# A change to a kernel

A Trainium2 kernel in raw Bass. Each change is traced through the code before it is run; then its result is given, and at the end why.

## The inputs

From the reference program:

~~~python
kernel_name = 'mk_seq_preln_d4_jaxref_r8_fb8ea1'
~~~

The reference program's inputs, by name, type and shape:

~~~text
L0_attn_x: float32 [4, 1024, 128]
L0_attn_W_Q: float32 [128, 128]
L0_attn_W_K: float32 [128, 128]
L0_attn_W_V: float32 [128, 128]
L0_attn_W_O: float32 [128, 128]
L0_ffn_w_gate: float32 [128, 8]
L0_ffn_w_expert: float32 [128, 128]
L0_ffn_b_expert: float32 [128]
L1_attn_qkv_w: float32 [3072, 128]
L1_attn_z_w: float32 [1024, 128]
L1_attn_b_w: float32 [8, 128]
L1_attn_a_w: float32 [8, 128]
L1_attn_conv_w: float32 [3072, 1, 4]
L1_attn_dt_bias: float32 [8]
L1_attn_A_log: float32 [8]
L1_attn_norm_w: float32 [128]
L1_attn_out_w: float32 [128, 1024]
L1_ffn_Wqkv: float32 [6, 128, 3072]
L1_ffn_q_scale: float32 [6, 64]
L1_ffn_k_scale: float32 [6, 64]
L1_ffn_Wo: float32 [6, 1024, 128]
L1_ffn_ln_g: float32 [6, 128]
L1_ffn_ln_b: float32 [6, 128]
L1_ffn_W1: float32 [6, 128, 682]
L1_ffn_b1: float32 [6, 682]
L1_ffn_W2: float32 [6, 341, 128]
L1_ffn_b2: float32 [6, 128]
L2_ffn_gate_w: float32 [8, 128]
L2_ffn_w1: float32 [8, 256, 128]
L2_ffn_w2: float32 [8, 128, 256]
L2_ffn_w3: float32 [8, 256, 128]
L3_attn_Wq: float32 [128, 128]
L3_attn_Wk: float32 [128, 128]
L3_attn_Wv: float32 [128, 128]
L3_attn_Wb: float32 [128, 4]
L3_attn_conv_q_w: float32 [128, 4]
L3_attn_conv_k_w: float32 [128, 4]
L3_attn_conv_v_w: float32 [128, 4]
L3_attn_local_w: float32 [128, 7]
L3_attn_mid_w: float32 [128, 25]
L3_attn_r_w1: float32 [184, 368]
L3_attn_r_b1: float32 [368]
L3_attn_r_w2: float32 [368, 16]
L3_attn_r_b2: float32 [16]
L3_attn_mix_w: float32 [4, 32]
L3_attn_onorm_w: float32 [32]
L3_attn_Wo: float32 [128, 128]
L3_ffn_router_w: float32 [8, 128]
L3_ffn_router_b: float32 [8]
L3_ffn_expert_w: float32 [8, 128, 128]
L3_ffn_expert_b: float32 [8, 128]
~~~

## The kernel

This version passes the check below. Parts that the changes do not touch are left out, as marked.

~~~python
from contextlib import ExitStack
import numpy as np
import concourse.bass as bass
from concourse import mybir
F32 = mybir.dt.float32
U32 = mybir.dt.uint32
ACT = mybir.ActivationFunctionType
ALU = mybir.AluOpType
AX = mybir.AxisListType
ds = bass.ds
P = 128
BATCH = 4
BLOCKS = 8
TILES = BATCH * BLOCKS
SEQ = BLOCKS * P
# ... lines 16 to 26 left out
    def sb(self, name, shape, dt=F32):
        return self.ctx.enter_context(self.nc.sbuf_tensor(f"{self.name}_{name}", shape, dt))
# ... lines 29 to 41 left out
class Constants:
    def __init__(self, table):
        self.all = table
        (self.ident, self.ones, self.upto, self.after, self.strict, self.neg_upper,
# ... lines 46 to 58 left out
def spread(ap, n):
    return ap.unsqueeze(2).broadcast_to([ap.shape[0], ap.shape[1], n])
# ... lines 61 to 71 left out
def layernorm_stage(nc, X, XN, XNT, c):
    NGROUPS = TILES // LN_GROUP
    with Stage(nc, f"ln{nc.next_id()}") as st:
# ... lines 75 to 79 left out
        with nc.Block(no_gpsimd_drain=True) as block:
            @block.vector
            def _(v):
                def measure(g):
# ... lines 84 to 91 left out
                    r = slice(g * LN_GROUP, (g + 1) * LN_GROUP)
                    v.tensor_scalar(var[:, r], mv[:, r, 1], LN_EPS, None, ALU.add).then_inc(s["var_ready"], 1)
                def normalize(g):
                    r = slice(g * LN_GROUP, (g + 1) * LN_GROUP)
# ... lines 96 to 110 left out
            def _(a):
                for g in range(NGROUPS):
                    r = slice(g * LN_GROUP, (g + 1) * LN_GROUP)
# ... lines 114 to 149 left out
            @block.vector
            def _(v):
                for n, (dst, src) in enumerate(pairs):
                    a, b = src.shape
                    v.wait_ge(s["turned_ready"], n + 1)
                    v.tensor_copy(dst, turned[0:b, n % 4, 0:a]).then_inc(s["copied"], 1)
                v.wait_ge(s["copied"], len(pairs))
        st.end_step()
HEADS0 = 16
HD0 = P // HEADS0
HG = 4
ROWS = P // HG
NGRP = HEADS0 // HG
# ... lines 163 to 173 stand in the diff
        self.slot_a, self.slot_v, self.ring_a, self.ring_v = [], [], [], []
        for n in range(4):
            self.add_slot(("qkv", 0, n), "av")
        self.add_slot(("q", 0), "a")
        self.add_slot(("k", 0), "a")
# ... lines 179 to 207 stand in the diff
        self.slot[key] = len(self.slot_a)
        self.slot_a.append((self.slot_a[-1] if self.slot_a else 0) + ("a" in readers))
        self.slot_v.append((self.slot_v[-1] if self.slot_v else 0) + ("v" in readers))
    def add_ring(self, key, reader):
        self.ring[key] = len(self.ring_a)
        self.ring_a.append((self.ring_a[-1] if self.ring_a else 0) + (reader == "a"))
        self.ring_v.append((self.ring_v[-1] if self.ring_v else 0) + (reader == "v"))
    def ring_read_a(self, key):
        return self.ring_a[self.ring[key]]
    def ring_read_v(self, key):
        return self.ring_v[self.ring[key]]
    def slot_read_a(self, key):
        return self.slot_a[self.slot[key]]
    def slot_read_v(self, key):
        return self.slot_v[self.slot[key]]
WEIGH_HEADS = ((2, 3), (0, 1))
def l0_attention_stage(nc, X, XN, XNT, c, W_Q, W_K, W_V, W_O, alibi):
    with Stage(nc, "a0") as outer:
# ... lines 226 to 228 left out
        Qtok = outer.sb("Qtok", [P, 2, BLOCKS, HEADS0, ROWS])
        Ktok = XN.rearrange("p t (h r) -> p (t h) r", r=ROWS).rearrange("p (t h) r -> p t h r", h=HEADS0)
        Vaug = outer.sb("Vaug", [P, 2, BLOCKS, HEADS0, ROWS])
        slopes = outer.sb("slopes", [P, BLOCKS, HEADS0])
        pv = outer.ps("pv")
        with Stage(nc, "a0c") as st:
            s = st.sems("loaded q_zeroed zeroed")
            with nc.Block(no_gpsimd_drain=True) as block:
# ... lines 237 to 240 left out
                def _(g):
                    g.memset(Qtok[:], 0.0).then_inc(s["q_zeroed"], 1)
                    g.wait_ge(s["q_zeroed"], 1)
                    g.memset(Qtok[:, :, :, :, SLOPE_ROW:SLOPE_ROW + 1], 1.0).then_inc(s["q_zeroed"], 1)
                    g.memset(Qtok[:, :, :, :, MAX_ROW:MAX_ROW + 1], HEADROOM).then_inc(s["q_zeroed"], 1)
                    g.wait_ge(s["q_zeroed"], 3)
                @block.vector
                def _(v):
                    v.memset(Ktok, 0.0)
                    v.memset(Vaug[:], 0.0)
                    v.memset(pv[:], 0.0)
                    v.tensor_scalar(WT[:, 0, :], WT[:, 0, :], HD0 ** -0.5, None, ALU.mult).then_inc(s["zeroed"], 1)
                    v.wait_ge(s["zeroed"], 1)
                    v.memset(Ktok[:, :, :, MAX_ROW:MAX_ROW + 1], 1.0)
                    v.memset(Vaug[:, :, :, :, HD0:HD0 + 1], 1.0)
                    v.wait_ge(s["loaded"], 16)
                    v.tensor_copy(Ktok[:, :, :, SLOPE_ROW], slopes[:]).then_inc(s["zeroed"], 1)
                    v.wait_ge(s["zeroed"], 2)
            st.end_step()
        with Stage(nc, "a0h") as st:
            causal_heads(nc, st, X, XNT, c, WT, WOT, Qtok, Ktok, Vaug, pv)
def causal_heads(nc, st, X, XNT, c, WT, WOT, Qtok, Ktok, Vaug, pv):
    plan = HeadPlan()
    QT = st.sb("QT", [P, 2, SEQ])
# ... lines 265 to 271 stand in the diff
    OT = st.sb("OT", [P, 2, 512])
    slots = st.ps("slots", (P, 4, 512))
    ring = st.ps("ring", (P, 3, 512))
    s = st.sems("slot_full slot_a slot_v ring_full ring_a ring_v weighed sums_out max_done masked "
                "diagonal rsum_done max_reset")
    def slot_of(key):
        n = plan.slot[key] % 2
        return slots[:, 2 * n:2 * n + 2, :]
    def ring_of(key):
        return ring[:, plan.ring[key] % 3, :]
    def heads_of(g, j0, n):
        return slice(g * HG + j0, g * HG + j0 + n)
    with nc.Block(no_gpsimd_drain=True) as block:
        @block.tensor
        def _(pe):
            def take_slot(key):
                i = plan.slot[key]
                if i >= 2:
                    if plan.slot_a[i - 2]:
                        pe.wait_ge(s["slot_a"], plan.slot_a[i - 2])
                    if plan.slot_v[i - 2]:
                        pe.wait_ge(s["slot_v"], plan.slot_v[i - 2])
                return slot_of(key)
            def take_ring(key):
                i = plan.ring[key]
                if i >= 3:
                    if plan.ring_a[i - 3]:
                        pe.wait_ge(s["ring_a"], plan.ring_a[i - 3])
                    if plan.ring_v[i - 3]:
                        pe.wait_ge(s["ring_v"], plan.ring_v[i - 3])
                return ring_of(key)
            def project(b, n):
                o = take_slot(("qkv", b, n))
                for k in range(2):
                    at = (b * BLOCKS + 2 * n + k) * P
                    last = pe.matmul(o[:, k, 0:3 * P], XNT[:, at:at + P], WT[:].rearrange("p w n -> p (w n)"),
                                     start=True, stop=True)
                last.then_inc(s["slot_full"], 1)
            def turn(n, tok, key):
                o = take_slot(key)
                for t in range(BLOCKS):
# ... lines 313 to 360 stand in the diff
                    last = pe.transpose(o[:, t * P:(t + 1) * P],
                                        Qtok[:, n // NGRP % 2, 4 * k + t, heads_of(n % NGRP, 0, HG), :]
                                        .rearrange("p h r -> p (h r)"), c.ident)
                last.then_inc(s["ring_full"], 1)
            def turn_sums(n, k):
                o = take_ring(("o", n, k))
                pe.wait_ge(s["sums_out"], 2 * n + k + 1)
                for t in range(4):
                    last = pe.transpose(o[:, t * P:(t + 1) * P], sums[:, k, t * P:(t + 1) * P], c.ident)
                last.then_inc(s["ring_full"], 1)
            def turn_mixed(b, k):
                o = take_ring(("ot", b, k))
                pe.wait_ge(s["ring_v"], plan.ring_read_v(("o", b * NGRP + NGRP - 1, k)))
                for t in range(4):
                    last = pe.transpose(o[:, t * P:(t + 1) * P], O[:, b % 2, 4 * k + t, :], c.ident)
                last.then_inc(s["ring_full"], 1)
            def output(b, k):
                o = take_ring(("out", b, k))
                pe.wait_ge(s["ring_a"], plan.ring_read_a(("ot", b, k)))
                for t in range(4):
                    last = pe.matmul(o[:, t * P:(t + 1) * P], OT[:, k, t * P:(t + 1) * P], WOT[:], start=True, stop=True)
# ... lines 382 to 420 stand in the diff
        def _(a):
            def split(b, n):
                key = ("qkv", b, n)
                a.wait_ge(s["slot_full"], plan.slot[key] + 1)
                for w, tok in enumerate((Qtok[:, b % 2], Ktok, Vaug[:, b % 2])):
                    last = a.activation(tok[:, 2 * n, :, 0:HD0],
                                        slot_of(key)[:, 0, w * P:(w + 1) * P].rearrange("p (h d) -> p h d", d=HD0),
                                        ACT.Copy)
                last.then_inc(s["slot_a"], 1)
            def keep(key, to):
                a.wait_ge(s["slot_full"], plan.slot[key] + 1)
                a.activation(to, slot_of(key).rearrange("p k n -> p (k n)"), ACT.Copy).then_inc(s["slot_a"], 1)
            def keep_set(n):
# ... lines 434 to 441 stand in the diff
                    for j in WEIGH_HEADS[half]:
                        key = ("weigh", n, r, j)
                        a.wait_ge(s["ring_full"], plan.ring[key] + 1)
                        a.activation(E[:, m % 3, j, 0:w], ring_of(key)[:, 0:w], ACT.Exp).then_inc(s["ring_a"], 1)
            def take_sums(n, k):
                a.wait_ge(s["weighed"], n * ROUNDS0 + CHUNK_END[k] + 1)
                a.activation(sums[:, k, :], pv[:], ACT.Copy).then_inc(s["sums_out"], 1)
            def keep_ring(key, to):
                a.wait_ge(s["ring_full"], plan.ring[key] + 1)
                a.activation(to, ring_of(key), ACT.Copy).then_inc(s["ring_a"], 1)
            for n in range(4):
                split(0, n)
# ... lines 454 to 493 stand in the diff
                v.wait_ge(s["slot_full"], plan.slot[key] + 1)
                for w, tok in enumerate((Qtok[:, b % 2], Ktok, Vaug[:, b % 2])):
# ... lines 496 to 526 stand in the diff
                o = ring_of(key).rearrange("p (t h d) -> p t h d", t=4, h=HG)
                count["rsum"] += 1
                v.reciprocal(rsum[:], o[:, :, :, HD0]).then_inc(s["rsum_done"], 1)
                v.wait_ge(s["rsum_done"], count["rsum"])
                g = n % NGRP
                v.tensor_tensor(O[:, n // NGRP % 2, 4 * k:4 * k + 4, g * HG * HD0:(g + 1) * HG * HD0]
                                .rearrange("p t (h d) -> p t h d", d=HD0), o[:, :, :, 0:HD0],
                                rsum[:].unsqueeze(3).broadcast_to([P, 4, HG, HD0]), ALU.mult).then_inc(s["ring_v"], 1)
            def add_output(b, k):
                key = ("out", b, k)
                v.wait_ge(s["ring_full"], plan.ring[key] + 1)
                mine = X[:, b * BLOCKS + 4 * k:b * BLOCKS + 4 * k + 4, :]
                v.tensor_tensor(mine, ring_of(key).rearrange("p (t d) -> p t d", t=4), mine,
                                ALU.add).then_inc(s["ring_v"], 1)
            for n in range(4):
# ... lines 542 to 556 stand in the diff
    st.end_step()
EXPERTS = 8
CAPACITY = 100
def l0_ffn_stage(nc, X, XNT, c, w_gate, w_expert, b_expert):
    with Stage(nc, "f0") as outer:
        wg = outer.sb("wg", [P, EXPERTS])
        we = outer.sb("we", [P, P])
        bias = outer.sb("bias", [1, P])
        seen = outer.sb("seen", [P, EXPERTS])
        with Stage(nc, "f0w") as st:
            s = st.sems("loaded")
            with nc.Block(no_gpsimd_drain=True) as block:
                @block.sync
# ... lines 570 to 578 left out
        with Stage(nc, "f0s") as st:
# ... lines 580 to 582 left out
            at = st.sb("at", [P, G, 8], U32)
# ... lines 584 to 588 left out
            add = st.sb("add", [P, EXPERTS])
# ... lines 590 to 593 left out
            with nc.Fori(0, TILES // G) as i:
                with nc.Block(no_gpsimd_drain=True) as block:
# ... lines 596 to 618 left out
                    def _(v):
# ... lines 620 to 625 left out
                        v.tensor_tensor(ex[:], lg[:], top[:, :, 0:1].broadcast_to([P, G, EXPERTS]),
                                        ALU.subtract).then_inc(s["shifted"], 1)
                        for j in range(G):
                            last = v.max_index(at[:, j, :], top[:, j, :], lg[:, j, :])
                        step(last)
                        step(v.tensor_copy(atf[:], at[:]))
# ... lines 632 to 635 left out
                        step(v.tensor_reduce(total[:], ex[:], AX.X, ALU.add))
# ... lines 637 to 640 left out
                        v.tensor_reduce(keep[:], kept[:], AX.X, ALU.add)
                        step(v.tensor_reduce(add[:], choice[:].rearrange("p j e -> p e j"), AX.X, ALU.add))
# ... lines 643 to 656 left out
def l1_gates_stage(nc, XNT, c, a_b_wT, dt_row, alog_row, g_all, beta_all):
    H = HEADS1
    with Stage(nc, "g1") as outer:
# ... lines 660 to 677 left out
        with Stage(nc, "g1s") as st:
# ... lines 679 to 683 left out
            with nc.Fori(0, TILES // G) as i:
                with nc.Block(no_gpsimd_drain=True) as block:
# ... lines 686 to 705 left out
                    def _(v):
# ... lines 707 to 715 left out
                        v.tensor_tensor(g_all[:, ds(i * G, G), :], relu[:], rate[:].broadcast_to([P, G, H]),
# ... lines 717 to 719 left out
def l1_attention_stage(nc, X, XNT, c, d):
    H = HEADS1
    xnt4 = XNT[:].rearrange("p (b s) -> p b s", b=BATCH)
    with Stage(nc, "a1") as outer:
# ... lines 724 to 727 left out
        rows = outer.sb("rows", [1, 2 * H + P])
        norm_w = outer.sb("norm_w", [P, 1, P])
        masks = outer.sb("masks", [P, len(LEVELS), P])
        with Stage(nc, "a1c") as st:
            pn = st.ps("pn", (P, P))
            s = st.sems("loaded row_ready done")
            with nc.Block(no_gpsimd_drain=True) as block:
                @block.sync
                def _(sp):
                    sp.dma_start(rows[:, 0:H], d["L1_attn_dt_bias"].rearrange("(a d) -> a d", a=1)).then_inc(s["loaded"], 16)
                    sp.dma_start(rows[:, H:2 * H], d["L1_attn_A_log"].rearrange("(a d) -> a d", a=1)).then_inc(s["loaded"], 16)
                    sp.dma_start(rows[:, 2 * H:], d["L1_attn_norm_w"].rearrange("(a d) -> a d", a=1)).then_inc(s["loaded"], 16)
# ... lines 740 to 742 left out
                def _(pe):
                    pe.wait_ge(s["loaded"], 64)
                    pe.matmul(pn[:], c.ones[0:1, :], rows[:, 2 * H:], start=True, stop=True).then_inc(s["row_ready"], 1)
# ... lines 746 to 751 left out
        l1_gates_stage(nc, XNT, c, abT, rows[:, 0:H], rows[:, H:2 * H], g_all, beta_all)
# ... lines 753 to 791 left out
def delta_chunk_steps(nc, st, X, xnt4, c, wT, taps, S, hist, gh, bh, masks, norm_w):
# ... lines 793 to 796 left out
    ga, E, Eincl, Estrict = (st.sb(n, four) for n in ("ga", "E", "Eincl", "Estrict"))
# ... lines 798 to 809 left out
    def pipeline_step(block, k, chained, prepare=None, recur=None):
# ... lines 811 to 908 left out
        def _(a):
# ... lines 910 to 917 left out
            if prepare is not None:
# ... lines 919 to 921 left out
                for at, n in enumerate((1, 0, 2)):
# ... lines 923 to 930 left out
                a.activation(E[:], bank[4][:], ACT.Exp).then_inc(s["E_ready"], 1)
# ... lines 932 to 950 left out
        def _(g):
# ... lines 952 to 956 left out
            if prepare is not None:
# ... lines 958 to 963 left out
                g.tensor_tensor(Estrict[:], E[:], c.strict.unsqueeze(1).broadcast_to(four), ALU.mult).then_inc(s["strict_ready"], 1)
                g.wait_ge(s["N_ready"], k + 1)
                for n in range(K):
                    g.tensor_tensor(Nlev[:, n], N[:], masks[:, n:n + 1, :].broadcast_to(four), ALU.mult).then_inc(s["Nlev_ready"], 1)
                    if n == 2:
                        g.tensor_tensor(Eincl[:], E[:], c.upto.unsqueeze(1).broadcast_to(four), ALU.mult).then_inc(s["incl_ready"], 1)
# ... lines 970 to 973 left out
        def _(v):
            step = Chain(v, s["chain"])
            step.n = chained[0]
            def convolve(at, n):
                v.wait_ge(s["raw_copied"], 3 * k + at + 1)
# ... lines 979 to 985 left out
            if prepare is not None:
# ... lines 987 to 994 left out
                v.tensor_tensor(ga[:], c.after.unsqueeze(1).broadcast_to(four), spread(gcol[:], P), ALU.mult).then_inc(s["ga_ready"], 1)
# ... lines 996 to 1019 left out
            if recur is not None:
# ... lines 1021 to 1023 left out
                step(v.tensor_reduce(msq[:], osq[:], AX.X, ALU.add))
# ... lines 1025 to 1044 left out
            if prepare is not None:
                idn = c.ident.unsqueeze(1).broadcast_to(four)
# ... lines 1047 to 1051 left out
                for n in range(1, K):
# ... lines 1053 to 1061 left out
                    if n == 2:
# ... lines 1063 to 1066 left out
                        v.tensor_tensor(gatez[:, w], gatez[:, w], norm_w[:].broadcast_to(four),
# ... lines 1068 to 1099 left out
HDW = 64
INNER = HEADSW * HDW
WINDOW = 32
KEYS = WINDOW + P
HALFW = P // 2
# ... lines 1105 to 1110 left out
def l1_ffn_stage(nc, X, padded, XNT, c, d):
    Y = padded[:, 1:TILES + 1, :]
    with Stage(nc, "w") as outer:
# ... lines 1114 to 1136 left out
        with nc.Fori(0, DEPTH) as l:
            with Stage(nc, "wl") as st:
# ... lines 1139 to 1141 left out
                with nc.Block(no_gpsimd_drain=True) as block:
                    @block.sync
                    def _(sp):
# ... lines 1145 to 1152 left out
                        for n, (k0, k1) in enumerate(PIECES):
                            loads.append((w2[0:k1 - k0, n, :], d["L1_ffn_W2"][ds(l, 1), k0:k1, :].rearrange("a p n -> (a p) n")))
                            for half in range(2):
                                loads.append((b1[0:k1 - k0, half, n:n + 1],
                                              d["L1_ffn_b1"][ds(l, 1), half * UNITS + k0:half * UNITS + k1]
# ... lines 1158 to 1167 left out
                    def _(v):
# ... lines 1169 to 1171 left out
                        for n in range(2):
                            v.tensor_tensor(scaled[:, 2 * n], rope[:, 2 * n],
                                            qks[:, n:n + 1, :].broadcast_to([P, BLOCKS + 1, HDW]), ALU.mult)
                            for k in range(2):
                                o, p = k * 32, 32 - k * 32
                                v.tensor_tensor(scaled[:, 2 * n + 1, :, o:o + 32], rope[:, 2 * n + 1, :, o:o + 32],
                                                qks[:, n:n + 1, p:p + 32].broadcast_to([P, BLOCKS + 1, 32]), ALU.mult)
# ... lines 1179 to 1191 left out
def window_attention_steps(nc, st, Y, XNT, c, scaled, band, has_prev, shifts, wqkv, wo):
    H = HEADSW
# ... lines 1194 to 1199 left out
    rot, part = (XNT[:, n * 2 * INNER:(n + 1) * 2 * INNER].rearrange("p (n h d) -> p n h d", n=2, d=HDW)
# ... lines 1201 to 1225 left out
    def pipeline_step(block, k, u, project=None, score=None, attend=None):
        w = 1 - u
        @block.gpsimd
        def _(g):
# ... lines 1230 to 1235 left out
            if score is not None:
# ... lines 1237 to 1239 left out
                g.tensor_tensor(kT[:, w, :, 0:WINDOW], kT[:, u, :, P:KEYS],
                                has_prev[:, 1, ds(project[1], 1)].unsqueeze(2).broadcast_to([P, H // 2, WINDOW]),
                                ALU.mult).then_inc(s["kT_kept"], 1)
            if project is not None:
                for n, done in enumerate(("q_rot", "k_sum")):
                    g.wait_ge(s["part_ready"], 2 * k + n + 1)
                    g.tensor_tensor(rot[:, n], rot[:, n], part[:, n], ALU.add).then_inc(s[done], 1)
            if score is not None:
# ... lines 1248 to 1265 left out
        def _(a):
# ... lines 1267 to 1300 left out
            if score is not None:
# ... lines 1302 to 1305 left out
            if score is not None:
# ... lines 1307 to 1318 left out
            if score is not None:
# ... lines 1320 to 1328 left out
        def _(pe):
            def scores(n):
                hs = groups[n]
                m = len(hs) // 2
                if k >= 1 or n >= 1:
                    pe.wait_ge(s["sc_ready"], NG * k + n)
                for h in hs:
                    bank, at = (h - hs[0]) // m, (h - hs[0]) % m * KEYS
                    last = pe.matmul(scored[:, bank, at:at + KEYS], qT[:, u, h, :], kT[:, u, h // 2, :],
# ... lines 1338 to 1344 left out
            def turn(n, first, done):
                for i in range(H // 2):
                    last = pe.transpose(front[:, first + i // 4, (i % 4) * P:(i % 4 + 1) * P],
                                        rot[:, n, 2 * i:2 * i + 2, :].rearrange("p h d -> p (h d)"), c.ident)
                last.then_inc(s[done], 1)
# ... lines 1350 to 1363 left out
            if score is not None:
# ... lines 1365 to 1382 left out
            if score is not None:
# ... lines 1384 to 1410 left out
            if score is not None:
                scores(2)
            if project is not None:
# ... lines 1414 to 1416 left out
                turn(0, 2, "qT_ps")
# ... lines 1418 to 1423 left out
            if project is not None:
                pe.wait_ge(s["k_rot"], k + 1)
                pe.wait_ge(s["v_ready"], k + 1)
                turn(1, 0, "kT_ps")
# ... lines 1428 to 1433 left out
        def _(v):
            def masked_max(n):
                hs = groups[n]
                m = len(hs) // 2
# ... lines 1438 to 1440 left out
                at = hs[0]
                v.tensor_tensor(sc[:, at:at + 2 * m, :].rearrange("p (k a) x -> p k a x", k=2),
                                scored[:, :, 0:m * KEYS].rearrange("p k (a x) -> p k a x", a=m),
                                band[:, ds(score[1], 1), :].unsqueeze(2).broadcast_to([P, 2, m, KEYS]),
                                ALU.add).then_inc(s["sc_ready"], 1)
                v.wait_ge(s["sc_ready"], NG * k + n + 1)
                v.tensor_reduce(smax[:, at:at + 2 * m], sc[:, at:at + 2 * m, :], AX.X, ALU.max).then_inc(s["max_ready"], 1)
                v.wait_ge(s["max_ready"], NG * k + n + 1)
                v.scalar_tensor_tensor(out=bias[:, at:at + 2 * m], in0=smax[:, at:at + 2 * m], scalar=-1.0,
                                       in1=rnorm[:, u, 0, at:at + 2 * m], op0=ALU.mult, op1=ALU.mult).then_inc(s["bias_ready"], 1)
            def rotate(n, ready):
                src = front[:, 2 * n:2 * n + 2, :].rearrange("p k (h d) -> p (k h) d", d=HDW)
                cos = scaled[:, 2 * n, ds(project[1], 1), :].broadcast_to([P, H, HDW])
# ... lines 1454 to 1459 left out
                for i in range(2):
                    p0, p1 = i * 32, 32 - i * 32
                    last = v.tensor_tensor(part[:, n, :, p0:p0 + 32], src[:, :, p1:p1 + 32],
                                           sin[:, :, p0:p0 + 32].broadcast_to([P, H, 32]), ALU.mult)
# ... lines 1464 to 1467 left out
            if score is not None:
# ... lines 1469 to 1477 left out
            if project is not None:
                if k >= 1:
                    v.wait_ge(s["rnorm_ready"], 3 * k)
                v.tensor_reduce(norm[:].rearrange("p n h -> p (n h)"), sq[:].rearrange("p n h d -> p (n h) d"),
                                AX.X, ALU.add).then_inc(s["norm_in"], 1)
            if score is not None:
# ... lines 1484 to 1499 left out
            if score is not None:
# ... lines 1501 to 1528 left out
    with nc.Fori(0, BATCH) as b:
        with nc.Fori(0, BLOCKS // STEPS) as i:
            with nc.Block(no_gpsimd_drain=True) as block:
                for k in range(STEPS):
                    place = i * STEPS + k
                    at = b * BLOCKS + place
                    pipeline_step(block, k, k % 2, project=(at + 1, place + 1), score=(at, place), attend=at - 1)
# ... lines 1536 to 1539 left out
def geglu_steps(nc, st, Y, c, shifts, w1, w2, b1, gb):
# ... lines 1541 to 1552 left out
    with nc.Block(no_gpsimd_drain=True) as block:
        def tiles_of(i):
            return slice(i * G, (i + 1) * G)
# ... lines 1556 to 1585 left out
        def _(pe):
            def shift(i):
# ... lines 1588 to 1590 left out
                rows = xf[:, :, HALFW:P]
                pe.matmul(rows, shifts[:, 0, :], Y[:, tiles_of(i), HALFW:P], start=True, stop=False)
                if i % PER_BATCH == 0:
                    pe.matmul(rows[:, 1:G, :], shifts[:, 1, :], Y[:, t0:t0 + G - 1, HALFW:P], start=False, stop=True)
                else:
                    pe.matmul(rows, shifts[:, 1, :], Y[:, t0 - 1:t0 + G - 1, HALFW:P], start=False, stop=True)
                pe.matmul(xf[:, :, 0:HALFW], c.ident, Y[:, tiles_of(i), 0:HALFW], start=True,
                          stop=True).then_inc(s["shifted"], 1)
            def turn(i):
                pe.wait_ge(s["xn_ready"], i + 1)
                if i >= 1:
                    pe.wait_ge(s["xnT_ready"], i)
                for j in range(G):
                    last = pe.transpose(xnp[:, j * P:(j + 1) * P], xn[:, j, :], c.ident)
                last.then_inc(s["xn_ps"], 1)
# ... lines 1606 to 1627 left out
            turn(0)
            shift(1)
            pe.wait_ge(s["ones_set"], 1)
            for i in range(GROUPS):
# ... lines 1632 to 1639 left out
                if i + 1 < GROUPS:
                    turn(i + 1)
# ... lines 1642 to 1698 left out
def l2_attention_stage(nc, X, XN, XNT, c):
    with Stage(nc, "a2") as st:
# ... lines 1701 to 1704 left out
        diag = st.sb("diag", [P, BLOCKS, P])
# ... lines 1706 to 1708 left out
        E = st.sb("E", [P, BLOCKS, SEQ])
# ... lines 1710 to 1714 left out
        with nc.Fori(0, BATCH) as b:
            with nc.Block(no_gpsimd_drain=True) as block:
                @block.scalar
                def _(a):
# ... lines 1719 to 1723 left out
                    for t in range(BLOCKS):
                        a.wait_ge(s["sim_ready"], t + 1)
                        a.activation(E[:, t, :], sim[:, t % 2, :], ACT.Exp).then_inc(s["exps"], 1)
# ... lines 1727 to 1731 left out
                def _(v):
# ... lines 1733 to 1735 left out
                    v.tensor_reduce(norm2[:], squares[:], AX.X, ALU.add).then_inc(s["norm2_ready"], 1)
# ... lines 1737 to 1739 left out
                    for t in range(BLOCKS):
                        last = v.tensor_scalar(diag[:, t, :], c.ident, rnorm[:, t:t + 1], None, ALU.mult)
# ... lines 1742 to 1762 left out
                def _(pe):
                    pe.wait_ge(s["diag_ready"], 1)
                    for t in range(BLOCKS):
                        last = pe.matmul(wide[:, 0, t * P:(t + 1) * P], c.ones, diag[:, t, :], start=True, stop=True)
# ... lines 1767 to 1778 left out
                    for t in range(BLOCKS):
                        if t >= 2:
                            pe.wait_ge(s["out_used"], t - 1)
                        for k in range(BLOCKS):
                            last = pe.matmul(out[:, t % 2, 0:P + 1], E[:, k, t * P:(t + 1) * P], xv[:, k, :],
# ... lines 1784 to 1788 left out
def l2_ffn_stage(nc, X, XNT, c, gate_w, w1, w2, w3):
    with Stage(nc, "f2") as outer:
# ... lines 1791 to 1801 left out
        with Stage(nc, "f2s") as st:
# ... lines 1803 to 1808 left out
            at = st.sb("at", [P, G, 8], U32)
# ... lines 1810 to 1821 left out
            with nc.Fori(0, TILES // G) as i:
                with nc.Block(no_gpsimd_drain=True) as block:
# ... lines 1824 to 1862 left out
                    def _(v):
# ... lines 1864 to 1869 left out
                        for j in range(G):
                            last = v.max_index(at[:, j, :], top[:, j, :], lg[:, j, :])
                        step(last)
                        v.tensor_scalar(size[:], lg[:], -1.0, None, ALU.mult)
                        step(v.tensor_copy(atf[:], at[:]))
# ... lines 1875 to 1879 left out
                        for ex, lim, k in ((ex1, lim1, 0), (ex2, lim2, 1)):
                            t = top[:, :, k:k + 1].broadcast_to([P, G, EXPERTS])
                            step(v.tensor_tensor(lim[:], size[:], t, ALU.max))
                            step(v.tensor_tensor(gap[:], t, lg[:], ALU.subtract))
                            step(v.scalar_tensor_tensor(out=lim[:], in0=lim[:], scalar=2 * JITTER, in1=gap[:],
                                                        op0=ALU.mult, op1=ALU.is_ge))
# ... lines 1886 to 1895 left out
                        v.tensor_reduce(total[:, 0, :], ex1[:], AX.X, ALU.add)
                        step(v.tensor_reduce(total[:, 1, :], ex2[:], AX.X, ALU.add))
# ... lines 1898 to 1947 left out
def l3_paths_stage(nc, outer, XNT, c, d, outs):
# ... lines 1949 to 1956 left out
    qk = outer.sb("qk", [P, 2, SEQ])
# ... lines 1958 to 1979 left out
    with nc.Fori(0, BATCH) as b:
        with Stage(nc, "a3p") as st:
            rawp = st.ps("rawp", (P, 3, SEQ))
            s = st.sems("raw_ready raw_copied conv_ready th_ready silu_ready done chain")
            with nc.Block(no_gpsimd_drain=True) as block:
# ... lines 1985 to 2002 left out
                def _(v):
# ... lines 2004 to 2016 left out
                    for n, dst in enumerate((qk[:, 0, :], qk[:, 1, :], vh[:, MID - 1:])):
# ... lines 2018 to 2025 left out
        with Stage(nc, "a3d") as st:
            l3_chunk_steps(nc, st, XNT, c, b, wb, masks, qk, vh, lm, S, outs)
def l3_chunk_steps(nc, st, XNT, c, b, wb, masks, qk, vh, lm, S, outs):
# ... lines 2029 to 2031 left out
    xs, q, k0, kn, kn_tok, q2, k2, R, u = (st.sb(n, [P, P]) for n in
                                           ("xs", "q", "k0", "kn", "kn_tok", "q2", "k2", "R", "u"))
# ... lines 2034 to 2044 left out
    def head(h):
        return slice(h * HD3, (h + 1) * HD3)
    with nc.Fori(0, BLOCKS) as ch:
        with nc.Block(no_gpsimd_drain=True) as block:
            @block.gpsimd
            def _(g):
                g.tensor_copy(k0[:], qk[:, 1, ds(ch * P, P)])
                g.tensor_copy(q[:], qk[:, 0, ds(ch * P, P)]).then_inc(s["q_ready"], 1)
# ... lines 2053 to 2056 left out
                for k in range(K):
                    g.tensor_tensor(Nlev[:, k], N[:], masks[:, k:k + 1, :].broadcast_to(four), ALU.mult).then_inc(s["Nlev_ready"], 1)
            @block.scalar
            def _(a):
                a.wait_ge(s["q_ready"], 1)
                a.activation(k2[:], k0[:], ACT.Square)
                a.activation(q2[:], q[:], ACT.Square).then_inc(s["sq_ready"], 1)
# ... lines 2064 to 2075 left out
            def _(pe):
                def heads_of(out, lhs, rhs, sem):
                    for h in range(HEADS3):
                        last = pe.matmul(out[:, h, :], lhs(h), rhs(h), start=True, stop=True)
                    last.then_inc(sem, 1)
# ... lines 2081 to 2086 left out
                pe.matmul(small[:, 0, 0:HEADS3], q2[:], c.head_blocks[:, 0:P:HD3], start=True, stop=True)
# ... lines 2088 to 2121 left out
            def _(v):
# ... lines 2123 to 2141 left out
                v.tensor_tensor(AT[:], big[:, :, 1], c.upto.unsqueeze(1).broadcast_to(four), ALU.mult).then_inc(s["AT_ready"], 1)
# ... lines 2143 to 2171 left out
def l3_router_stage(nc, outer, X, XNT, c, d, outs):
# ... lines 2173 to 2180 left out
    rows = outer.sb("rows", [1, 2, P])
# ... lines 2182 to 2366 left out
def l3_ffn_stage(nc, X, XNT, c, router_w, router_b, expert_w, expert_b):
    with Stage(nc, "f3") as outer:
# ... lines 2369 to 2382 left out
        with Stage(nc, "f3s") as st:
# ... lines 2384 to 2386 left out
            at = st.sb("at", [P, G, 8], U32)
# ... lines 2388 to 2449 left out
def build(nc, d, out, stages):
    with ExitStack() as ctx:
        def sb(name, shape):
            return ctx.enter_context(nc.sbuf_tensor(name, shape, F32))
        X = sb("X", [P, TILES, P])
# ... lines 2455 to 2457 left out
        for k, stage in enumerate(SUBLAYERS):
            if k in stages:
                with ExitStack() as inner:
                    padded = inner.enter_context(nc.sbuf_tensor(f"XN{k}", [P, TILES + 2, P], F32))
                    XN = padded[:, 1:TILES + 1, :]
                    XNT = inner.enter_context(nc.sbuf_tensor(f"XNT{k}", [P, TILES * P], F32))
# ... lines 2464 to 2491 left out
def more_constants():
    j, i = np.arange(P)[:, None], np.arange(P)[None, :]
    masks = [(j // (2 * n) == i // (2 * n)) & (j // n % 2 == 0) & (i // n % 2 == 1) for n in LEVELS]
    half = np.arange(0, HDW, 2, dtype=np.float32)
# ... lines 2496 to 2508 left out
    key = (np.arange(BLOCKS)[:, None] * P - WINDOW + np.arange(KEYS)[None, :])[None]
# ... lines 2510 to 2549 left out
~~~

## The check

Each version is built for the chip and then run in the instruction-level simulator with its race detector on. The run must end, and the outputs must be finite and agree with the reference within bounds. A version can fail by a data race, a semaphore race, a deadlock, NaN or inf, wrong values, a read of memory that it has not written, or a refusal by the build. The simulator fills memory that was never written with NaN and refuses most reads of bytes that still belong to an earlier tile.

## Change 1, to the kernel above

~~~diff
--- before.py
+++ after.py
@@ -163,11 +163,17 @@
 SETS = BATCH * NGRP
 SLOPE_ROW, MAX_ROW = HD0, HD0 + 1
 HEADROOM = 16.0
-SCORE_ROUNDS = [(t, k, min(512, (t + 1) * P - k * 512)) for t in range(BLOCKS) for k in range(t // 4 + 1)]
-WEIGH_ROUNDS = [(k, kb, min(512, (k + 1) * 512 - kb * P)) for k in range(2) for kb in range(4 * (k + 1))]
-ROUNDS0 = len(SCORE_ROUNDS)
-DIAGONAL = [kb // 4 == k for k, kb, _ in WEIGH_ROUNDS]
-CHUNK_END = (3, ROUNDS0 - 1)
+SCORE_ROUNDS = [[(0, 0, 128, 0), (2, 0, 384, 128)], [(1, 0, 256, 0), (5, 1, 256, 256)], [(3, 0, 512, 0)],
+                [(4, 0, 512, 0)], [(5, 0, 512, 0)], [], [(4, 1, 128, 0), (6, 1, 384, 128)], [(6, 0, 512, 0)],
+                [(7, 0, 512, 0)], [(7, 1, 512, 0)]]
+WEIGH_ROUNDS = [[(0, 0, 512, 0)], [(0, 1, 384, 0), (0, 3, 128, 384)], [(0, 2, 256, 0)],
+                [(1, 0, 512, 0)], [(1, 1, 512, 0)], [(1, 2, 512, 0)], [(1, 3, 512, 0)],
+                [(1, 4, 512, 0)], [(1, 5, 384, 0), (1, 7, 128, 384)], [(1, 6, 256, 0)]]
+ROUNDS0 = len(WEIGH_ROUNDS)
+TURN_ROUND = 5
+LAST_EARLY = 2
+CHUNK_START, CHUNK_END = (0, 3), (2, 9)
+DIAGONAL = [any(kb // 4 == k for k, kb, _, _ in pieces) for pieces in WEIGH_ROUNDS]
 class HeadPlan:
     def __init__(self):
         self.slot, self.ring = {}, {}
@@ -179,29 +185,28 @@
         for s in range(SETS + 2):
             for r in range(ROUNDS0):
                 for half in range(2):
-                    if s < SETS:
+                    if s < SETS and r != TURN_ROUND:
                         self.add_slot(("score", s, r, half), "v")
+                    if s + 1 < SETS and r == TURN_ROUND:
+                        self.add_slot(("qk"[half], s + 1), "a")
                     if 1 <= s <= SETS:
                         for j in WEIGH_HEADS[half]:
                             self.add_ring(("weigh", s - 1, r, j), "a")
                 if s % NGRP == NGRP - 1 and s + 1 < SETS and 1 <= r <= 4:
                     self.add_slot(("qkv", s // NGRP + 1, r - 1), "av")
-                if s + 1 < SETS and r == 9:
-                    self.add_slot(("q", s + 1), "a")
-                    self.add_slot(("k", s + 1), "a")
                 if s < SETS and r == 7:
                     self.add_ring(("q2", s, 0), "a")
                 if 1 <= s <= SETS and r == 1:
                     self.add_ring(("q2", s - 1, 1), "a")
-                if 1 <= s <= SETS and r == 6:
+                if 1 <= s <= SETS and r == 5:
                     self.add_ring(("o", s - 1, 0), "v")
                 if s >= 2 and r == 2:
                     self.add_ring(("o", s - 2, 1), "v")
                 if s >= 2 and (s - 2) % NGRP == NGRP - 1:
-                    if r == 5:
+                    if r == 4:
                         self.add_ring(("ot", (s - 2) // NGRP, 0), "a")
                         self.add_ring(("ot", (s - 2) // NGRP, 1), "a")
-                    if r == 9:
+                    if r == 8:
                         self.add_ring(("out", (s - 2) // NGRP, 0), "v")
                         self.add_ring(("out", (s - 2) // NGRP, 1), "v")
     def add_slot(self, key, readers):
@@ -265,7 +270,7 @@
     KT = st.sb("KT", [P, 3, SEQ])
     QT2 = st.sb("QT2", [P, 2, 512])
     E = st.sb("E", [P, 3, HG, 512])
-    part = st.sb("part", [P, 2, 2, HG])
+    part = st.sb("part", [P, 2, 4, HG])
     O = st.sb("O", [P, 2, BLOCKS, P])
     sums = st.sb("sums", [P, 2, 512])
     rsum = st.sb("rsum", [P, 4, HG])
@@ -313,48 +318,51 @@
                     last = pe.transpose(o[:, t // 4, t % 4 * P:(t % 4 + 1) * P],
                                         tok[:, t, heads_of(n % NGRP, 0, HG), :].rearrange("p h r -> p (h r)"), c.ident)
                 last.then_inc(s["slot_full"], 1)
-            def turn_set(n):
+            def turn_half(n, half):
                 b = n // NGRP
-                if n % NGRP == 0 and b >= 2:
-                    pe.wait_ge(s["max_reset"], b - 1)
-                if n % NGRP == 0:
+                if half == 0 and n % NGRP == 0:
+                    if b >= 2:
+                        pe.wait_ge(s["max_reset"], b - 1)
                     pe.wait_ge(s["slot_a"], plan.slot_read_a(("qkv", b, 3)))
                     pe.wait_ge(s["slot_v"], plan.slot_read_v(("qkv", b, 3)))
-                turn(n, Qtok[:, b % 2], ("q", n))
-                turn(n, Ktok, ("k", n))
+                if half == 0:
+                    turn(n, Qtok[:, b % 2], ("q", n))
+                else:
+                    turn(n, Ktok, ("k", n))
             def score(n, r, half):
-                t, k, w = SCORE_ROUNDS[r]
                 o = take_slot(("score", n, r, half))
-                for i in range(2):
-                    j = 2 * half + i
-                    rows = slice(j * ROWS, (j + 1) * ROWS)
-                    last = pe.matmul(o[:, i, 0:w], QT[rows, n % 2, t * P:(t + 1) * P],
-                                     KT[rows, n % 3, k * 512:k * 512 + w], start=True, stop=True)
+                for t, k, w, at in SCORE_ROUNDS[r]:
+                    for i in range(2):
+                        j = 2 * half + i
+                        rows = slice(j * ROWS, (j + 1) * ROWS)
+                        last = pe.matmul(o[:, i, at:at + w], QT[rows, n % 2, t * P:(t + 1) * P],
+                                         KT[rows, n % 3, k * 512:k * 512 + w], start=True, stop=True)
                 last.then_inc(s["slot_full"], 1)
             def again(n, r, half):
-                k, kb, w = WEIGH_ROUNDS[r]
                 for j in WEIGH_HEADS[half]:
                     o = take_ring(("weigh", n, r, j))
                     rows = slice(j * ROWS, (j + 1) * ROWS)
-                    pe.matmul(o[:, 0:w], KT[rows, n % 3, kb * P:(kb + 1) * P], QT2[rows, k, 512 - w:512],
-                              start=True, stop=True).then_inc(s["ring_full"], 1)
+                    for k, kb, w, at in WEIGH_ROUNDS[r]:
+                        last = pe.matmul(o[:, at:at + w], KT[rows, n % 3, kb * P:(kb + 1) * P],
+                                         QT2[rows, k, 512 - w:512], start=True, stop=True)
+                    last.then_inc(s["ring_full"], 1)
             def weigh(n, r):
-                k, kb, w = WEIGH_ROUNDS[r]
                 m = n * ROUNDS0 + r
                 pe.wait_ge(s["ring_a"], plan.ring_read_a(("weigh", n, r, WEIGH_HEADS[1][1])))
                 if DIAGONAL[r]:
                     pe.wait_ge(s["diagonal"], n * sum(DIAGONAL) + sum(DIAGONAL[:r + 1]))
-                if kb == 0 and 2 * n + k > 0:
-                    pe.wait_ge(s["sums_out"], 2 * n + k)
-                for j in range(HG):
-                    last = pe.matmul(pv[j * ROWS:(j + 1) * ROWS, 512 - w:512],
-                                     Vaug[:, n // NGRP % 2, kb, n % NGRP * HG + j, :], E[:, m % 3, j, 0:w],
-                                     start=(kb == 0), stop=(r in CHUNK_END))
+                if r in CHUNK_START and m > 0:
+                    pe.wait_ge(s["sums_out"], 2 * n + CHUNK_START.index(r))
+                for k, kb, w, at in WEIGH_ROUNDS[r]:
+                    for j in range(HG):
+                        last = pe.matmul(pv[j * ROWS:(j + 1) * ROWS, 512 - w:512],
+                                         Vaug[:, n // NGRP % 2, kb, n % NGRP * HG + j, :], E[:, m % 3, j, at:at + w],
+                                         start=(r in CHUNK_START), stop=(r in CHUNK_END))
                 last.then_inc(s["weighed"], 1)
             def turn_shifted(n, k):
                 o = take_ring(("q2", n, k))
                 if k == 0:
-                    pe.wait_ge(s["slot_v"], plan.slot_read_v(("score", n, 3, 1)))
+                    pe.wait_ge(s["slot_v"], plan.slot_read_v(("score", n, LAST_EARLY, 1)))
                 else:
                     pe.wait_ge(s["max_done"], n + 1)
                 for t in range(4):
@@ -382,39 +390,40 @@
                 last.then_inc(s["ring_full"], 1)
             for n in range(4):
                 project(0, n)
-            turn_set(0)
+            turn_half(0, 0)
+            turn_half(0, 1)
             for n in range(SETS + 2):
                 if n < SETS:
                     pe.wait_ge(s["slot_a"], plan.slot_read_a(("k", n)))
                 for r in range(ROUNDS0):
-                    if 1 <= n <= SETS and r in (0, 4):
-                        pe.wait_ge(s["ring_a"], plan.ring_read_a(("q2", n - 1, r // 4)))
+                    if 1 <= n <= SETS and r in CHUNK_START:
+                        pe.wait_ge(s["ring_a"], plan.ring_read_a(("q2", n - 1, CHUNK_START.index(r))))
                     for half in range(2):
-                        if n < SETS:
+                        if n < SETS and r != TURN_ROUND:
                             score(n, r, half)
+                        if n + 1 < SETS and r == TURN_ROUND:
+                            turn_half(n + 1, half)
                         if 1 <= n <= SETS:
                             again(n - 1, r, half)
-                    if r == 0 and n >= 2:
-                        weigh(n - 2, ROUNDS0 - 1)
-                    if r >= 1 and 1 <= n <= SETS:
-                        weigh(n - 1, r - 1)
+                        if half == 0 and r == 0 and n >= 2:
+                            weigh(n - 2, ROUNDS0 - 1)
+                        if half == 0 and r >= 1 and 1 <= n <= SETS:
+                            weigh(n - 1, r - 1)
                     if n % NGRP == NGRP - 1 and n + 1 < SETS and 1 <= r <= 4:
                         project(n // NGRP + 1, r - 1)
-                    if n + 1 < SETS and r == 9:
-                        turn_set(n + 1)
                     if n < SETS and r == 7:
                         turn_shifted(n, 0)
                     if 1 <= n <= SETS and r == 1:
                         turn_shifted(n - 1, 1)
-                    if 1 <= n <= SETS and r == 6:
+                    if 1 <= n <= SETS and r == 5:
                         turn_sums(n - 1, 0)
                     if n >= 2 and r == 2:
                         turn_sums(n - 2, 1)
                     if n >= 2 and (n - 2) % NGRP == NGRP - 1:
-                        if r == 5:
+                        if r == 4:
                             turn_mixed((n - 2) // NGRP, 0)
                             turn_mixed((n - 2) // NGRP, 1)
-                        if r == 9:
+                        if r == 8:
                             output((n - 2) // NGRP, 0)
                             output((n - 2) // NGRP, 1)
         @block.scalar
@@ -434,8 +443,8 @@
                 keep(("q", n), QT[:, n % 2, :])
                 keep(("k", n), KT[:, n % 3, :])
             def exps(n, r):
-                k, kb, w = WEIGH_ROUNDS[r]
                 m = n * ROUNDS0 + r
+                w = sum(piece[2] for piece in WEIGH_ROUNDS[r])
                 if m >= 3:
                     a.wait_ge(s["weighed"], m - 2)
                 for half in range(2):
@@ -454,40 +463,42 @@
             keep_set(0)
             for n in range(SETS + 2):
                 for r in range(ROUNDS0):
+                    if n >= 2 and r == 0:
+                        take_sums(n - 2, 1)
+                    if 1 <= n <= SETS and r == CHUNK_START[1]:
+                        take_sums(n - 1, 0)
+                    if n + 1 < SETS and r == TURN_ROUND:
+                        keep_set(n + 1)
                     if 1 <= n <= SETS:
                         exps(n - 1, r)
-                    if n >= 2 and r == 0:
-                        take_sums(n - 2, 1)
-                    if 1 <= n <= SETS and r == CHUNK_END[0] + 1:
-                        take_sums(n - 1, 0)
                     if n % NGRP == NGRP - 1 and n + 1 < SETS and 1 <= r <= 4:
                         split(n // NGRP + 1, r - 1)
-                    if n + 1 < SETS and r == 9:
-                        keep_set(n + 1)
                     if n < SETS and r == 7:
                         keep_ring(("q2", n, 0), QT2[:, 0, :])
                     if 1 <= n <= SETS and r == 1:
                         keep_ring(("q2", n - 1, 1), QT2[:, 1, :])
-                    if n >= 2 and (n - 2) % NGRP == NGRP - 1 and r == 5:
+                    if n >= 2 and (n - 2) % NGRP == NGRP - 1 and r == 4:
                         keep_ring(("ot", (n - 2) // NGRP, 0), OT[:, 0, :])
                         keep_ring(("ot", (n - 2) // NGRP, 1), OT[:, 1, :])
         @block.gpsimd
         def _(g):
             for n in range(SETS):
                 for r in range(ROUNDS0):
+                    m = n * ROUNDS0 + r
                     if DIAGONAL[r]:
-                        m = n * ROUNDS0 + r
+                        at = [piece[3] for piece in WEIGH_ROUNDS[r]]
                         g.wait_ge(s["ring_a"], plan.ring_read_a(("weigh", n, r, WEIGH_HEADS[1][1])))
-                        if r == 8 and n % NGRP == NGRP - 1:
-                            b = n // NGRP
-                            g.wait_ge(s["ring_a"], plan.ring_read_a(("q2", n, 1)))
-                            g.memset(Qtok[:, b % 2, :, :, MAX_ROW:MAX_ROW + 1], HEADROOM).then_inc(s["max_reset"], 1)
-                        g.affine_select(E[:, m % 3, :, 0:P], E[:, m % 3, :, 0:P], pattern=[[0, HG], [1, P]],
-                                        compare_op=ALU.is_ge, fill=0.0, base=0,
-                                        channel_multiplier=-1).then_inc(s["diagonal"], 1)
+                        for x in at:
+                            last = g.affine_select(E[:, m % 3, :, x:x + P], E[:, m % 3, :, x:x + P],
+                                                   pattern=[[0, HG], [1, P]], compare_op=ALU.is_ge, fill=0.0, base=0,
+                                                   channel_multiplier=-1)
+                        last.then_inc(s["diagonal"], 1)
+                    if r == ROUNDS0 - 1 and n % NGRP == NGRP - 1:
+                        b = n // NGRP
+                        g.wait_ge(s["ring_a"], plan.ring_read_a(("q2", n, 1)))
+                        g.memset(Qtok[:, b % 2, :, :, MAX_ROW:MAX_ROW + 1], HEADROOM).then_inc(s["max_reset"], 1)
         @block.vector
         def _(v):
-            mask = c.neg_upper.unsqueeze(1).broadcast_to([P, 2, P])
             count = {"masked": 0, "rsum": 0}
             def split(b, n):
                 key = ("qkv", b, n)
@@ -496,31 +507,28 @@
                     last = v.tensor_copy(tok[:, 2 * n + 1, :, 0:HD0],
                                          slot_of(key)[:, 1, w * P:(w + 1) * P].rearrange("p (h d) -> p h d", d=HD0))
                 last.then_inc(s["slot_v"], 1)
-            def row_max(n, r):
-                t, k, w = SCORE_ROUNDS[r]
-                if k == t // 4:
-                    for half in range(2):
-                        key = ("score", n, r, half)
-                        v.wait_ge(s["slot_full"], plan.slot[key] + 1)
-                        diag = slot_of(key)[:, :, w - P:w]
-                        v.tensor_tensor(diag, diag, mask, ALU.add).then_inc(s["masked"], 1)
-                        count["masked"] += 1
-                for half in range(2):
-                    key = ("score", n, r, half)
-                    hs = heads_of(n % NGRP, 2 * half, 2)
-                    to = Qtok[:, n // NGRP % 2, t, hs, MAX_ROW] if t < 4 else part[:, t % 2, k, 2 * half:2 * half + 2]
-                    if k == t // 4:
-                        v.wait_ge(s["masked"], count["masked"] - 1 + half)
-                    else:
-                        v.wait_ge(s["slot_full"], plan.slot[key] + 1)
-                    last = v.tensor_reduce(to, slot_of(key)[:, :, 0:w], AX.X, ALU.max, negate=True)
-                    last.then_inc(s["slot_v"], 1)
-                if k == 1:
-                    v.wait_ge(s["slot_v"], plan.slot_read_v(key))
-                    last = v.tensor_tensor(Qtok[:, n // NGRP % 2, t, heads_of(n % NGRP, 0, HG), MAX_ROW],
-                                           part[:, t % 2, 0, :], part[:, t % 2, 1, :], ALU.min)
-                    if t == BLOCKS - 1:
-                        last.then_inc(s["max_done"], 1)
+            def row_max(n, r, half):
+                key = ("score", n, r, half)
+                v.wait_ge(s["slot_full"], plan.slot[key] + 1)
+                o = slot_of(key)
+                pieces = SCORE_ROUNDS[r]
+                diag = [at + w - P for t, k, w, at in pieces if k == t // 4]
+                if diag:
+                    for x in diag:
+                        last = v.tensor_tensor(o[:, :, x:x + P], o[:, :, x:x + P],
+                                               c.neg_upper.unsqueeze(1).broadcast_to([P, 2, P]), ALU.add)
+                    last.then_inc(s["masked"], 1)
+                    count["masked"] += 1
+                    v.wait_ge(s["masked"], count["masked"])
+                hs = heads_of(n % NGRP, 2 * half, 2)
+                for t, k, w, at in pieces:
+                    to = Qtok[:, n // NGRP % 2, t, hs, MAX_ROW] if t < 4 else part[:, k, t - 4, 2 * half:2 * half + 2]
+                    last = v.tensor_reduce(to, o[:, :, at:at + w], AX.X, ALU.max, negate=True)
+                last.then_inc(s["slot_v"], 1)
+            def join_max(n):
+                v.wait_ge(s["slot_v"], plan.slot_read_v(("score", n, ROUNDS0 - 1, 1)))
+                v.tensor_tensor(Qtok[:, n // NGRP % 2, 4:8, heads_of(n % NGRP, 0, HG), MAX_ROW], part[:, 0], part[:, 1],
+                                ALU.min).then_inc(s["max_done"], 1)
             def normalize(n, k):
                 key = ("o", n, k)
                 v.wait_ge(s["ring_full"], plan.ring[key] + 1)
@@ -542,15 +550,18 @@
                 split(0, n)
             for n in range(SETS + 2):
                 for r in range(ROUNDS0):
-                    if n < SETS:
-                        row_max(n, r)
+                    if n < SETS and r != TURN_ROUND:
+                        row_max(n, r, 0)
+                        row_max(n, r, 1)
+                    if n < SETS and r == ROUNDS0 - 1:
+                        join_max(n)
                     if n % NGRP == NGRP - 1 and n + 1 < SETS and 1 <= r <= 4:
                         split(n // NGRP + 1, r - 1)
-                    if 1 <= n <= SETS and r == 6:
+                    if 1 <= n <= SETS and r == 5:
                         normalize(n - 1, 0)
                     if n >= 2 and r == 2:
                         normalize(n - 2, 1)
-                    if n >= 2 and (n - 2) % NGRP == NGRP - 1 and r == 9:
+                    if n >= 2 and (n - 2) % NGRP == NGRP - 1 and r == 8:
                         add_output((n - 2) // NGRP, 0)
                         add_output((n - 2) // NGRP, 1)
             v.wait_ge(s["ring_v"], plan.ring_read_v(("out", BATCH - 1, 1)))
~~~

### Trace

**Step 1. The diff by hunk.**
- Constants: SCORE_ROUNDS and WEIGH_ROUNDS become lists of pieces, `(t, k, w, at)` and `(k, kb, w, at)`; TURN_ROUND 5, LAST_EARLY 2, CHUNK_START, CHUNK_END; ROUNDS0 becomes 10.
- HeadPlan: q and k slots move into round 5, one per half; "o" moves to 5, "ot" to 4, "out" to 8.
- `part` becomes `[P, 2, 4, HG]`.
- PE: `turn_half`, `score`, `again`, `weigh` by pieces; `weigh` after half 0; the wait for "q2" 0 uses LAST_EARLY.
- Scalar: take_sums and keep_set move before exps.
- GpSimd: one or two affine_selects per diagonal round; memset at round 9.
- Vector: mask, row_max per half, join_max.

**Step 2. Coverage.** Required scores: t=0..3 with k=0, w 128, 256, 384, 512; t=4..7 with k=0 w=512, and k=1 w=128, 256, 384, 512. Listed: (0),(2); (1),(5,1,256); (3); (4,0); (5,0); (4,1,128),(6,1,384); (6,0); (7,0); (7,1). All 12 are present. Placements 128+384, 256+256 and 128+384 fill exactly 512 columns, one bank. Weigh: k=0: kb0 512, kb1 384, kb2 256, kb3 128; k=1: kb0..4 512, kb5 384, kb6 256, kb7 128. All are present.

**Step 3. Plan order against PE order.** Slots per (s, r): score half 0, then half 1 (or q, k at r=5), then qkv for r 1..4. PE calls score or turn_half inside the half loop and then `project`. Initial: qkv 0..3, q0, k0; PE matches. Ring: weigh for half 0 (2), half 1 (2), then q2,0 at r=7; q2,1 at r=1; o0 at 5; o1 at 2; ot at 4; out at 8. PE trailing order matches. At r=5 with n=16, n+1<SETS is false, so no turn; the plan agrees.

**Step 4. Reader order for slots.** Scalar: keep_set(n+1) at r=5, after splits at 1..4; plan order q,k after qkv. Counts are monotone. Vector: row_max halves, then split; the plan is score, then qkv in each round. Match. Ring on scalar: within (n,r) exps, then q2, then ot at r=4. Plan: weigh, q2, ot. Match. `take_sums` touches no ring. Ring on vector at r=5 o0, r=2 o1, r=8 out. Match.

**Step 5. Slot semaphore counts.** `take_slot` waits on slot i-2's readers. A cumulative count covers earlier ones. Slots alternate two 2-bank halves. row_max's last op increments slot_v after two reduces; VectorE completes in its FIFO queue, so the last increment covers both. Masked write: two tensor_tensor on disjoint columns, the last increments masked, then `v.wait_ge(s["masked"], count["masked"])`. Covered.

**Step 6. Does piece sharing of a bank break accumulation?** In `score`, each matmul uses start=True into the same bank at other columns. The Trainium skill's PSUM page says that flag clears bits, not data, and single matmuls accumulate nothing later. Data of the first piece remains. In `again` likewise. Row tiles: j=0 and j=1 read rows 0-31 and 32-63, different row tiles. In score, i picks bank i, and j = 2*half+i, so each bank receives one row tile per half. Two pieces to bank i share row tile j. Bank reuse by other rows comes after the slot wait. For `again`, each j takes its own ring bank; both pieces use the same row tile. No collision.

**Step 7. pv accumulation.** `weigh` now uses `start=(r in CHUNK_START)`; r=0 has kb 0 at w=512, r=3 has (1,0,512). For k=0: start at r=0, then r=1 pieces kb1 columns 128..511, kb3 columns 384..511, r=2 kb2. All accumulate. Each j writes quadrant j, start per quadrant. Stop at r=2 and r=9, where single pieces stand. The operand E is `[:, m % 3, j, at:at+w]`, partitions 0-127, output 32 partitions. Column position for kb: 512-w: kb1, k=0: queries 128..511. Correct; kb3: 384. For k=1, kb5: queries 640.., column 128, w 384; kb7 w 128. Correct.

**Step 8. Diagonal blocks.** DIAGONAL: rounds 0,1,2 (k=0, kb<4) and 7,8,9. Round 7 is (1,4): yes. Rounds 3..6 have kb 0..3 with k=1: false. sum is 6. All pieces in diagonal rounds are diagonal: r=1 kb1, kb3; r=8 kb5, kb7. GpSimd masks at x = at, first 128 columns: at=0 and 384. Keep where i - p ≥ 0. Correct. Only the last of two increments `diagonal`. Does this cover the first select? The two selects are on the same cores with the same partition range; each core works its own partitions in turn, and the writes are disjoint. The skill's GPSIMD page says a core starts the next instruction as soon as it finishes its share of the one before, and completion joins all eight, so the last one's completion implies each core finished the first. Closed.

**Step 9. E buffer reuse.** exps(m) waits weighed ≥ m-2, freeing m-3. GpSimd on m finished before weigh(m), as weigh waits on diagonal. Fine. Write widths: w sum is 512, 512, 256; `again` filled those columns of the ring bank.

**Step 10. pv and sums.** weigh(n,0) needs sums_out ≥ 2n; weigh(n,3) ≥ 2n+1. take_sums(n,0) waits `weighed ≥ 10n+3`, runs at scalar (n+1, r=3), before exps(n,3). take_sums(n,1) waits 10n+10, at (n+2, 0). PE weigh(n,9) runs at PE (n+2, 0) after half 0.
Could the move of take_sums before exps deadlock? take_sums(n-2,1) at (n,0) before exps(n-1,0) needs weigh(n-2,9), which PE issues after score(n,0,0) and again(n-1,0,half 0). again half 0 takes two ring banks; indexes i, i+1 wait on i-3, i-2. Ring before: (n-1, r=9) weigh four: i-4..i-1, as r=9 adds nothing else. All these are read by exps(n-2,9), before take_sums. So no cycle. That is why weigh sits after half 0: half 1's second bank would need the new exps.
At r=3: take_sums(n-1,0) needs weigh(n-1,2), issued at (n,3) after half 0. again(n-1,3,half 0) needs ring i-3,i-2, the previous round's: r=2 with possible o(n-2,1). Its last three are weigh j, weigh j, o1. exps of round 2 is before; normalize o1 is vector at r=2. Does vector depend on scalar's later work? row_max(n,3) comes after normalize. Closed.

**Step 11. sums buffer.** take_sums(n,k) writes sums[:,k] while turn_sums(n-1,k) read it earlier. turn_sums(n,0) at PE (n+1,5); take_sums(n+1,0) waits weighed at PE (n+2,3), later than that transpose in PE order, and MATMULs complete in order. turn_sums(n,1) at (n+2,2); take_sums(n+1,1) at (n+3,0). Later. Fine. turn_sums waits sums_out ≥ 2n+1 for k=0, k=1 2n+2. Satisfied by then.**Step 12. Q, K and max buffers.** turn_shifted(n,0) reads Qtok t 0..3, whose max is written in rounds 0..2; the wait on `("score", n, LAST_EARLY, 1)` covers them. k=1 waits `max_done` n+1. `part` entries: k=0 t 4..7 from rounds 3, 4, 7, 8; k=1 from 6, 1, 6, 9. All 8 are written before join_max, which waits slot_v of round 9 half 1. Shapes are [P,4,4] on each side. Diagonal offsets `at + w - P`: 0, 384; 128, 384; 384; 0, 384; 384. Each is the last block of its piece.
keep_set(n+1) at (n,5) writes QT[(n+1)%2]; score(n-1) read it last, before that transpose on PE. KT[(n+1)%3] was last read by again(n-2,9) at (n-1,9). The head groups of set n+1 still hold HEADROOM, since row_max(n) writes only `heads_of(n % NGRP, …)`.

**Step 13. Can keep_set before exps stall?** At (n,5) PE does turn q, again half 0, weigh(n-1,4), turn k. again half 0 needs ring i-3 and i-2, which are round 4's weigh or ot banks, read at scalar round 4 before keep_set. weigh(n-1,4) needs exps of round 4. turn k needs slot i-2: score(n,4,1) or qkv 3, read at round 4. None needs exps 5. At a batch change, turn_half(·,0) waits for split(b,3), scalar round 4 and vector round 4; both precede.

**Step 14. Batch reuse.** For b=2, turn at n=7 waits max_reset ≥ 1, posted by GpSimd at n=3, r=9, after ring_a of q2(3,1). Every reader of that Qtok row is done. Ktok is overwritten by splits at (4b+3, 1..4); its last turn was at (4b+2, 5), earlier on PE. Vaug for b-1 is last read at PE (4b+1,0), before the splits at 4b+3.

**Step 15. Tail.** n=16 does exps, weighs of set 15, turn_sums(15,0) at r=5. n=17: weigh(15,9), take_sums(15,1), turn_sums r=2, turn_mixed r=4 waiting on o(15,k), output r=8, add_output r=8. Everything awaited is produced. `part` grows by 64 bytes per partition; the total cannot be formed from the printed lines.

**Step 16. Weighing.** No fault survived. The riskiest change is the scalar queue waiting for `weighed` before its own exps; it is closed by `if half == 0 and r == 0 and n >= 2` (and its r ≥ 1 twin), issued before any ring bank that needs those exps. The second is shared banks with start=True, closed by data being left in place. The forecast is that the version should pass, with residual doubt on unprinted lines.

Verdict before the run: it passes the check (chance of passing: 88 in 100).

### Result

The version failed with a semaphore race.

~~~text
SemaphoreRace: Pool (I-9121) clears semaphore 127:a0h_max_reset from 4 to 0 but is not ordered after these increments of it, which may then land after it:
  Pool (I-7771) (incremented it to 4)
~~~

## Trying a fix

The message says that Pool's clear of `a0h_max_reset` is not ordered after Pool's own increment to 4. GpSimd posts `max_reset` once per batch, so 4 comes from n = 15. The PE waits only for `b - 1` at b = 2 and 3, that is for 1 and 2. Before the change the memset stood ahead of the round 8 `affine_select`, and later `diagonal` counts awaited by `weigh` covered it. The line `if r == ROUNDS0 - 1 and n % NGRP == NGRP - 1:` now puts the last memset behind the last select, with no later awaited completion. A repair can supply a wait for all BATCH increments. A wait after GpSimd's loop does so and keeps the new placement. The final counts of the other semaphores printed in this block are all awaited.

~~~diff
--- before.py
+++ after.py
@@ -498,4 +498,5 @@
                         g.wait_ge(s["ring_a"], plan.ring_read_a(("q2", n, 1)))
                         g.memset(Qtok[:, b % 2, :, :, MAX_ROW:MAX_ROW + 1], HEADROOM).then_inc(s["max_reset"], 1)
+            g.wait_ge(s["max_reset"], BATCH)
         @block.vector
         def _(v):
~~~

The four memsets at n = 3, 7, 11 and 15 raise `max_reset` to exactly BATCH = 4, so the new wait ends and orders the last increment before Pool's clear. No engine needs a later GpSimd instruction in this block, so the wait adds no cycle. The remaining risk is a second fault that the clear's message hid, such as a data race in the packed rounds; the printed counts show none, which makes a pass likely. Chance of passing: 90 in 100.

The patched version passed the check.

The run confirms that ordering Pool's last `max_reset` increment before the clear removes the fault, and that no second one was hidden; the patched version was not run on a chip. The patch cures the fault with one wait at the end of GpSimd's loop. It gives up no part of the change. It keeps the memsets at n = 11 and 15, whose rows no later batch uses.

## Why change 1 failed

The rule comes from the message: every earlier increment of a semaphore has to be ordered before the clear, also one whose count no engine needs. The clear itself is in lines that are left out; that Pool issues it is known from the message.

On a chip, the Trainium skill's PSUM page says, the sequencer awaits dispatch, not completion, so a late increment is possible. Much work follows the memset, so actual harm is unclear (not run).

The trace in hindsight. Step 14 went wrong by omission. It followed only "b=2, turn at n=7 waits max_reset ≥ 1, posted by GpSimd at n=3, r=9", and never counted the other posts. Step 15 then closed with "Everything awaited is produced", which is only half the test. Whether every increment is ordered before the semaphore is cleared was not asked.

The diff showed the gap: it moves the memset from before `g.affine_select(...)` to after `last.then_inc(s["diagonal"], 1)`, and round 9 is the last round. No step compared the old and new order of those two instructions. The patched version adds the missing wait and leaves that new order as it is.

The other recounted numbers hold: six diagonal rounds, the round indices for `part`, the slot and ring order, and the diagonal offsets.

To carry over. For each semaphore that is cleared, find what orders each of its earlier increments before the clear, such as a wait that counts it, a wait on a later completion that covers it, or, for an increment on a compute instruction, a drain of the engine that made it. Compare the number of increments with the highest value awaited, and look again whenever an incrementing instruction is moved or an awaited one is taken away.
